# A change to a kernel

A Trainium2 kernel in raw Bass. Each change is traced through the code before it is run; then its result is given, and at the end why.

## The inputs

From the reference program:

~~~python
kernel_name = 'mk_sandwich_d1_jaxref_r8_e04fa8'
_drawn_inputs = setup_inputs
def setup_inputs(seed: int=0):
    np.random.seed(seed)
    _w = jnp.asarray
    def _L0_attn_setup():
        import jax, jax.numpy as jnp
        import numpy as np
        DIM = 256
        HIDDEN = 256
        HEADS = 4
        HD = HIDDEN // HEADS
        EPS = 1e-06
        BATCH = 4
        SEQ = 256
        key = jax.random.key(seed)
        k0, k1, k2, k3 = jax.random.split(key, 4)
        s = 0.02
        x = jax.random.normal(k0, (BATCH, SEQ, DIM), dtype=jnp.float32)
        W_in = jax.random.normal(k1, (HIDDEN, DIM), dtype=jnp.float32) * s
        W_gate = jax.random.normal(k2, (4 * HIDDEN, HIDDEN), dtype=jnp.float32) * s
        b_gate = jnp.zeros((4 * HIDDEN,), dtype=jnp.float32)
        rms_w = jnp.ones((HD,), dtype=jnp.float32)
        W_out = jax.random.normal(k3, (DIM, HIDDEN), dtype=jnp.float32) * s
        return {'x': x, 'W_in': W_in, 'W_gate': W_gate, 'b_gate': b_gate, 'rms_w': rms_w, 'W_out': W_out}
    _L0_attn_in = _L0_attn_setup()
    def _L0_ffn_setup():
        import jax, jax.numpy as jnp
        import numpy as np
        ALPHA = 1.702
        LIMIT = 7.0
        TOP_K = 4
        B, S, H = (1, 128, 256)
        E, D = (16, 256)
        key = jax.random.key(seed)
        ks = jax.random.split(key, 7)
        s = 0.02
        return {'hidden_states': jax.random.normal(ks[0], (B, S, H), dtype=jnp.float32), 'router_weight': jax.random.normal(ks[1], (E, H), dtype=jnp.float32) * s, 'router_bias': jax.random.normal(ks[2], (E,), dtype=jnp.float32) * s, 'gate_up_proj': jax.random.normal(ks[3], (E, H, 2 * D), dtype=jnp.float32) * s, 'gate_up_proj_bias': jax.random.normal(ks[4], (E, 2 * D), dtype=jnp.float32) * s, 'down_proj': jax.random.normal(ks[5], (E, D, H), dtype=jnp.float32) * s, 'down_proj_bias': jax.random.normal(ks[6], (E, H), dtype=jnp.float32) * s}
    _L0_ffn_in = _L0_ffn_setup()
    _d = {'L0_attn_x': _L0_attn_in['x'], 'L0_attn_W_in': _L0_attn_in['W_in'], 'L0_attn_W_gate': _L0_attn_in['W_gate'], 'L0_attn_b_gate': _L0_attn_in['b_gate'], 'L0_attn_rms_w': _L0_attn_in['rms_w'], 'L0_attn_W_out': _L0_attn_in['W_out'], 'L0_ffn_router_weight': _L0_ffn_in['router_weight'], 'L0_ffn_router_bias': _L0_ffn_in['router_bias'], 'L0_ffn_gate_up_proj': _L0_ffn_in['gate_up_proj'], 'L0_ffn_gate_up_proj_bias': _L0_ffn_in['gate_up_proj_bias'], 'L0_ffn_down_proj': _L0_ffn_in['down_proj'], 'L0_ffn_down_proj_bias': _L0_ffn_in['down_proj_bias']}
    _x0 = _d['L0_attn_x']
    _d['L0_attn_x'] = jax.random.normal(jax.random.fold_in(jax.random.key(seed), 1), (16, 256, 256), dtype=_x0.dtype)
    del _x0
    return _d
def setup_inputs(seed=0):
    import zlib
    import numpy as np
    out = dict(_drawn_inputs(seed))
    spreads = {'L0_attn_b_gate': (0.0, 0.1), 'L0_attn_rms_w': (1.0, 0.2)}
    factors = {}
    for name, (base, spread) in spreads.items():
        noise = np.random.default_rng([zlib.crc32(name.encode()), seed]).standard_normal(out[name].shape)
        drawn = base * np.exp(spread * noise) if base else spread * noise
        out[name] = jnp.asarray(drawn.astype(out[name].dtype))
    for name, factor in factors.items():
        out[name] = (out[name] * factor).astype(out[name].dtype)
    return out
~~~

## The kernel

This version passes the check below. Parts that the changes do not touch are left out, as marked.

~~~python
import concourse.bass as bass
from concourse import mybir
from contextlib import ExitStack
import math
import numpy as np
P = 128
BATCH, SEQ, DIM = 16, 256, 256
TOKENS = BATCH * SEQ
HEADS, HD = 4, 64
PAIRS = 2
KT = DIM // P
BLK = 512
# ... lines 13 to 17 left out
E, TOPK, FF = 16, 4, 256
# ... lines 19 to 30 left out
LIMIT, ALPHA = 7.0, 1.702
GLU_TOP = LIMIT * (1.0 + math.tanh(LIMIT * ALPHA / 2))
EXP_LOW = 40
LN_EPS, RMS_EPS = 1e-5, 1e-6
MAGIC = float(0x5F3759DF)
ZIN = 8
PART = 1024
PARTS_GU, PARTS_DN = E * KT * 2 * FF // PART, E * KT * DIM // PART
PARTS = PARTS_GU + PARTS_DN
LATE = 6
AHEAD = 3
EARLY_SPLIT = 8
X_BITS, A_BITS = 11, 9
PER_TURN = 96
C_IDENT, C_HALF, C_IOTA, C_BASE, C_DEST, C_SEL = 0, 128, 130, 146, 162, 178
C_PAD = C_SEL + 8 * P
# ... lines 47 to 53 stand in the diff
    c = np.zeros((P, C_LEN), np.float32)
    p = np.arange(P)
    c[:, C_IDENT:C_IDENT + P] = np.eye(P)
    c[:, C_HALF:C_HALF + 2] = (p[:, None] // HD) == np.arange(2)
    c[:, C_IOTA:C_IOTA + E] = np.arange(E)
    c[:, C_BASE:C_BASE + E] = np.arange(E) * REGION
    c[:, C_DEST:C_DEST + BT * TOPK] = (TOPK * (P * np.arange(BT)[None, :, None] + p[:, None, None])
                                       + np.arange(TOPK)).reshape(P, -1)
    for j in range(BT):
        for q in range(PAIRS):
            for half in range(2):
# ... lines 65 to 70 stand in the diff
    b = np.zeros((P, B_LEN), np.float32)
    b[:, B_TRI:B_TRI + P] = p[:, None] < p
    b[:, B_ONE:B_ONE + P] = 1.0
    return c, b
class Link:
    def __init__(self, eng, sem):
        self.eng, self.sem, self.n, self.turn = eng, sem, 0, 0
    def __call__(self, ins, apart=False):
        ins.then_inc(self.sem, 1)
        self.n += 1
        self.eng.wait_ge(self.sem, self.n + self.turn)
        if apart:
            self.eng.nop(nofuse=True)
    def send(self, ins):
        ins.then_inc(self.sem, 1)
        self.n += 1
        return self.n + self.turn
    def wait(self, count):
        self.eng.wait_ge(self.sem, count)
    def start(self, i, per):
        self.turn, self.per, self.first = i * per, per, self.n
# ... lines 92 to 98 stand in the diff
    ALU = mybir.AluOpType
    ACT = mybir.ActivationFunctionType
    AX = mybir.AxisListType.X
    ds = bass.ds
    ctx = ExitStack()
    with ctx:
        def sb(name, shape, dt=f32):
            return ctx.enter_context(nc.sbuf_tensor(name, shape, dt))
        def sem(name):
            return ctx.enter_context(nc.semaphore(name))
        routed = nc.dram_tensor("routed", [PAD0 + SPARE * P, ROW], f32, kind="Internal").ap()
        routed16 = routed.bitcast(f16)
        expert_out = nc.dram_tensor("expert_out", [ZROWS + (E + SPARE) * P, DIM], f32, kind="Internal").ap()
        X = sb("X", [P, NTILE, DIM])
        W = sb("W", [P, (PARTS + AHEAD) * PART])
        K = sb("K", [P, C_LEN])
        KB = sb("KB", [P, B_LEN], bf16)
        Wd = sb("Wd", [P, NTILE, E])
        sub_own = sb("sub_own", [P, PART])
        Bdn = sb("Bdn", [E, DIM])
        tab_row = sb("tab_row", [1, TILES], i32)
        tab_e = sb("tab_e", [1, TILES], i32)
        tab_pad = sb("tab_pad", [1, E], i32)
        small = sb("small", [P, 1024])
        arena = sb("arena", [P, 11552])
# ... lines 124 to 130 stand in the diff
        def cut(n, parts=P):
            lo = at[0]
            at[0] += n
            assert at[0] <= 11552
            return arena[0:parts, lo:lo + n]
        WcT = cut(KT * GATES).rearrange("p (k g) -> p k g", k=KT)
        WoT = cut(PAIRS * DIM).rearrange("p (k g) -> p k g", k=PAIRS)
        WrT = cut(KT * E).rearrange("p (k g) -> p k g", k=KT)
        xn = cut(BT * DIM).rearrange("p (j d) -> p j d", j=BT)
        xT = cut(KT * BLK).rearrange("p (k t) -> p k t", k=KT)
        stage = at[0]
        g_o = [cut(PAIRS * BLK).rearrange("p (k t) -> p k t", k=PAIRS) for _ in range(2)]
        cell = [cut(PAIRS * BLK).rearrange("p (k t) -> p k t", k=PAIRS) for _ in range(2)]
        WgT = arena[:, stage:stage + KT * GATES].rearrange("p (k g) -> p k g", k=KT)
        WiT = arena[:, stage + KT * GATES:stage + KT * GATES + KT * DIM].rearrange("p (k g) -> p k g", k=KT)
        g_i, g_c, csq, g_f, cn, hT, yn, x2T = [
            W[:, n * PART:(n + 1) * PART].rearrange("p (k t) -> p k t", k=k)
            for n, k in zip((0, 1, *range(PARTS + AHEAD - LATE, PARTS + AHEAD)), (PAIRS,) * 6 + (BT, KT))]
        spread = [arena[:, stage - KT * BLK - BT * DIM + 2 * FF + n * P:
                        stage - KT * BLK - BT * DIM + 2 * FF + (n + 1) * P] for n in range(2)]
        x2 = yn
        junk = cut(PART // 2).bitcast(bf16)
        rows = [cut(BT * ROW).rearrange("p (j d) -> p j d", j=BT) for _ in range(2)]
        rows16 = [r.bitcast(f16) for r in rows]
        at[0] = 0
# ... lines 156 to 160 left out
        up, glu = [[cut(FF) for _ in range(2)] for _ in range(2)]
        sg, act_ = [[cut(FF) for _ in range(NB)] for _ in range(2)]
        yb = [cut(DIM) for _ in range(UN)]
        dst = [m[:, 0:1].bitcast(u32) for m in meta]
        wgt = [m[:, 1:2] for m in meta]
        zz = [cut(2 * DIM).rearrange("p (u d) -> p u d", u=2) for _ in range(2)]
        sT = [cut(BT * P, E) for _ in range(2)]
        ws = [cut(BT * E).rearrange("p (j e) -> p j e", j=BT) for _ in range(2)]
        yz = [cut(BT * DIM).rearrange("p (j d) -> p j d", j=BT) for _ in range(2)]
        zin = [W[:, n * PART:(n + 1) * PART].rearrange("p (k d) -> p k d", k=TOPK) for n in range(ZIN)]
        zs = [W[:, n * PART:(n + 1) * PART].rearrange("p (u k d) -> p u k d", u=2, k=2)
              for n in range(ZIN, ZIN + ZIN // 2)]
        sat = [0]
        def tiny(n, dt=f32, parts=P):
            lo = sat[0]
            sat[0] += n
            assert sat[0] <= 1024
            v = small[0:parts, lo:lo + n]
# ... lines 179 to 185 stand in the diff
        st2 = tiny(BT * 6).rearrange("p (j s) -> p j s", s=6)
        mv2 = tiny(BT * 2).rearrange("p (j s) -> p j s", s=2)
        mv3 = tiny(BT * 2).rearrange("p (j s) -> p j s", s=2)
        mr1 = tiny(NTILE)
        rs = tiny(BT + BT * HEADS)
        r2, mr2, mr3 = tiny(BT), tiny(BT), tiny(BT)
        rT = tiny(P, parts=BT * HEADS)
        top = tiny(BT * 8).rearrange("p (j s) -> p j s", s=8)
        topi = tiny(BT * 8, u32).rearrange("p (j s) -> p j s", s=8)
        logit = tiny(BT * E).rearrange("p (j s) -> p j s", s=E)
        topf = tiny(BT * TOPK).rearrange("p (j s) -> p j s", s=TOPK)
        wexp = tiny(BT * TOPK).rearrange("p (j s) -> p j s", s=TOPK)
        wsum = tiny(BT)
        dest = tiny(BT * TOPK).rearrange("p (j s) -> p j s", s=TOPK)
        slotf = tiny(BT * TOPK).rearrange("p (j s) -> p j s", s=TOPK)
        slot = [tiny(BT * TOPK, i32) for _ in range(2)]
        nt_col, dl_col, end_col = [tiny(1, parts=E) for _ in range(3)]
        cnt_i = tiny(1, i32, parts=E)
        ssq = tiny(PARTS)
        peak, peak_all, expo = tiny(1), tiny(1), tiny(1, i32)
        w_scale = [tiny(1), tiny(1)]
        gu_one, gu_inv, act_scale, y_inv = tiny(1), tiny(1), tiny(1), tiny(1)
        gu_hi, gu_lo, glu_hi, tanh_scale = tiny(1), tiny(1), tiny(1), tiny(1)
        oh = sb("oh", [P, BT, TOPK, E])
        prod = sb("prod", [P, BT, TOPK, E])
        slot_e = sb("slot_e", [P, BT, E])
        chosen = sb("chosen", [P, BT, E], bf16)
        before = sb("before", [P, E], bf16)
        mstep = sb("mstep", [P, E])
        ended = xT[0:E, 0, 0:TILES]
        rowf = xT[0:1, 1, 0:TILES]
        s_const, s_w, s_moe, s_gate = sem("s_const"), sem("s_w"), sem("s_moe"), sem("s_gate")
        s_last = sem("s_last")
        s_late, squared, peak_ready, peak_mm = sem("s_late"), sem("squared"), sem("peak_ready"), sem("peak_mm")
# ... lines 220 to 225 stand in the diff
        xn_ready, xT_mm, xT_ready = sem("xn_ready"), sem("xT_mm"), sem("xT_ready")
        gate_mm, gate_act, f_ready = sem("gate_mm"), sem("gate_act"), sem("f_ready")
        u_ready = sem("u_ready")
        cell_ready, csq_ready, ms_mm = sem("cell_ready"), sem("csq_ready"), sem("ms_mm")
        rms_ready, rT_mm, rT_ready, rb_mm = sem("rms_ready"), sem("rT_mm"), sem("rT_ready"), sem("rb_mm")
        cn_ready, tanh_ready, h_ready = sem("cn_ready"), sem("tanh_ready"), sem("h_ready")
        y_mm, r2_ready, yn_ready = sem("y_mm"), sem("r2_ready"), sem("yn_ready")
        r1_ready, r3_ready = sem("r1_ready"), sem("r3_ready")
        x2_ready, x2T_mm, x2T_ready = sem("x2_ready"), sem("x2T_mm"), sem("x2T_ready")
        log_mm, wdiff, wexp_ready = sem("log_mm"), sem("wdiff"), sem("wexp_ready")
        chosen_ready, rank_mm, before_ready = sem("chosen_ready"), sem("rank_mm"), sem("before_ready")
        slot_ready = sem("slot_ready")
        rows_sent = [sem(f"rows_sent{b}") for b in range(2)]
        rows_free = sem("rows_free")
        v_link = sem("v_link")
        cnt_mm, nt_ready, end_mm, cmp_ready = sem("cnt_mm"), sem("nt_ready"), sem("end_mm"), sem("cmp_ready")
# ... lines 242 to 286 left out
        def source(c):
            return W[:, ds((c + AHEAD) * PART, PART)]
        def halves(c, down):
            both = W16[:, ds(c * (2 * PART), 2 * PART)].rearrange("p (e h x) -> p h e x", e=2 if down else 1, h=2)
            return both[:, 0, :, :], both[:, 1, :, :]
        def on(s0, lag):
            return 0 <= s0 - lag < NBLK
        @block.sync
        def _(sp):
            sp.sem_inc(rows_free, 2)
            sp.sem_inc(low_done, AHEAD)
            sp.sem_inc(squared, 1)
            sp.sem_inc(zz_free, ZIN // 2)
            sp.sem_inc(y2_ready, 2)
            sp.sem_inc(yz_ready, 2)
            def load_x(b):
                sp.dma_start(X[:, BT * b:BT * (b + 1), :], x_v[:, BT * b:BT * (b + 1), :]).then_inc(s_x[b % 2], 16)
            sp.dma_start(WiT, w_in).then_inc(s_gate, 16)
            sp.dma_start(WgT, w_gate).then_inc(s_gate, 16)
            load_x(0)
            sp.dma_start(K[:, :], cst).then_inc(s_const, 16)
# ... lines 308 to 317 stand in the diff
            sp.dma_start(Bdn[:, :], b_dn).then_inc(s_moe, 16)
            sp.wait_ge(s_const, 32)
            spare = routed[PAD0:PAD0 + SPARE * P, :].rearrange("(k p) d -> p k d", p=P)
            sp.dma_start(spare[:, :, 0:ROW - 2], K[:, C_PAD - DIM:C_SPARE - 2].unsqueeze(1).to_broadcast([P, SPARE, ROW - 2])).then_inc(pad_sent, 16)
            sp.dma_start(spare[:, :, ROW - 2:ROW], K[:, C_SPARE:C_TILE].rearrange("p (k d) -> p k d", d=2)).then_inc(pad_sent, 16)
            sp.wait_ge(kb_ready, 1)
            def load_weights(lo, hi, done):
                w, first = (w_gu, 0) if lo < PARTS_GU else (w_dn, PARTS_GU)
                sp.dma_start(W[:, (lo + AHEAD) * PART:(hi + AHEAD) * PART],
# ... lines 327 to 336 stand in the diff
            for c in range(PARTS - LATE, PARTS - 2, 2):
                load_weights(c, c + 2, s_late)
            sp.wait_ge(log_mm, NBLK)
            sp.wait_ge(lo_ready, NBLK)
            load_weights(PARTS - 2, PARTS, s_last)
            sp.wait_ge(tab_ready, 1)
            pad = K[:, C_PAD - DIM:C_SPARE]
            for e in range(E):
                first = sp.value_load(tab_pad[0:1, e:e + 1], min_val=e * REGION, max_val=e * REGION + TOKENS)
                sp.dma_start(routed[ds(first, P), :], pad).then_inc(pad_sent, 16)
            sp.wait_ge(pad_sent, 16 * (E + 2))
            for b in range(2):
                sp.wait_ge(rows_sent[b], 16 * BT * TOPK * NBLK // 2)
            def load_tile(j, u):
                r = sp.value_load(tab_row[0:1, j:j + 1], min_val=0, max_val=PAD0 + (SPARE - 1) * P)
                e = sp.value_load(tab_e[0:1, j:j + 1], min_val=0, max_val=E - 1)
# ... lines 353 to 373 left out
        def _(pe):
# ... lines 375 to 397 left out
            def mean_square(t):
                pe.wait_ge(csq_ready, t + 1)
                for j in range(BT):
                    for q in range(PAIRS):
                        last = mm(PS[:, 6, HEADS * j + 2 * q:HEADS * j + 2 * q + 2], csq[:, q, j * P:(j + 1) * P],
                                  K[:, C_HALF:C_HALF + 2], start=True, stop=True)
# ... lines 404 to 407 left out
            def rms_spread(t, later):
# ... lines 409 to 411 left out
                for q in range(PAIRS):
                    for j in range(BT):
                        lo = C_SEL + (j * PAIRS + q) * P
                        last = mm(PS[:, 4 + q, j * P:(j + 1) * P], K[0:BT * HEADS, lo:lo + P], rT,
                                  start=True, stop=True)
                last.then_inc(rb_mm, 1)
            def out_product(t):
                pe.wait_ge(h_ready, t + 1)
                for j in range(BT):
                    for q in range(PAIRS):
                        last = mm(PS[:, 4 + j // 2, (j % 2) * DIM:(j % 2 + 1) * DIM], hT[:, q, j * P:(j + 1) * P],
                                  WoT[:, q, :], start=(q == 0), stop=(q == PAIRS - 1))
                last.then_inc(y_mm, 1)
            def transposes_x2(t):
                pe.wait_ge(x2_ready, t + 1)
                for k in range(KT):
                    for j in range(BT):
                        last = nc.tensor.transpose(PS[:, k, j * P:(j + 1) * P], x2[:, j, k * P:(k + 1) * P], ident)
                    last.then_inc(x2T_mm, 1)
            def logits(t, later):
# ... lines 432 to 438 stand in the diff
                        last = mm(PS[:, 7, E * j:E * (j + 1)], x2T[:, k, j * P:(j + 1) * P], WrT[:, k, :],
                                  start=(k == 0), stop=(k == KT - 1))
                last.then_inc(log_mm, 1)
            def ranks(t):
                pe.wait_ge(chosen_ready, t + 1)
                pe.wait_ge(before_ready, t + 1)
                R = PS[:, 7, 256:256 + BT * E].rearrange("p (j e) -> p j e", e=E)
                mm(R, triB, chosen[:, :, :], start=True, stop=False)
                mm(R, oneB, before[:, :].unsqueeze(1).to_broadcast([P, BT, E]), start=False, stop=False)
                for j in range(BT - 1):
                    last = mm(R[:, j + 1:BT, :], oneB,
                              chosen[:, j:j + 1, :].to_broadcast([P, BT - 1 - j, E]),
                              start=False, stop=(j == BT - 2))
                last.then_inc(rank_mm, 1)
            def peaks(which):
                pe.wait_ge(peak_ready, which + 1)
                nc.tensor.transpose(PS[:, 2, which * P:(which + 1) * P], spread[which], ident).then_inc(peak_mm, 1)
            def step(s, s0, i=None):
                new, mid, old = on(s0, 0), on(s0, 1), on(s0, 2)
                for c in range(CHUNKS):
# ... lines 459 to 461 left out
                        gates(s, c, s0 > 0)
                    if c == 1 and mid:
                        mean_square(s - 1)
                    if c == 3 and mid:
                        rms_transpose(s - 1)
                    if c == 3 and s0 == NBLK:
                        pe.wait_ge(gate_act, 8 * NBLK)
                        peaks(0)
                    if c == 3 and mid:
                        rms_spread(s - 1, s0 > 1)
                    if c == 3 and old:
                        transposes_x2(s - 2)
                    if c == 4 and old:
                        logits(s - 2, s0 > 2)
                    if c == 4 and mid:
                        out_product(s - 1)
# ... lines 478 to 484 stand in the diff
            steps(pe, step)
            pe.wait_ge(before_ready, NBLK + 1)
            mm(PS[0:1, 0, 0:E], KB[:, B_ONE:B_ONE + 1], before[:, :], start=True, stop=True)
            mm(PS[0:E, 1, 0:1], before[:, :], KB[:, B_ONE:B_ONE + 1], start=True, stop=True).then_inc(cnt_mm, 1)
            pe.wait_ge(nt_ready, 1)
            mm(PS[0:E, 2, 0:1], K[0:E, C_TRI16:C_TRI16 + E], nt_col, start=True, stop=True).then_inc(end_mm, 1)
            pe.wait_ge(cmp_ready, 1)
            mm(PS[0:1, 3, 0:TILES], K[0:E, C_TRI16 + E - 1:C_TRI16 + E], ended, start=True, stop=True)
            mm(PS[0:1, 4, 0:TILES], dl_col, ended, start=True, stop=True).then_inc(tab_mm, 1)
            pe.wait_ge(tab_ready, 1)
            peaks(1)
            pe.wait_ge(low_done, PARTS + AHEAD)
            def gate_up(j, e):
                acc = PS[:, j % 4, :]
                pe.wait_ge(xq_in[j % UN], 16 * (j // UN + 1))
                w = W16[:, ds(e * (2 * PART), 2 * PART)]
                for k in range(KT):
                    hi, lo = [w[:, h * PART + k * 2 * FF:h * PART + (k + 1) * 2 * FF] for h in range(2)]
# ... lines 503 to 512 left out
            def down(j, e):
# ... lines 514 to 517 left out
                w = W16[:, ds(e * PART + PARTS_GU * 2 * PART, PART)]
                for k in range(KT):
                    hi, lo = [w[:, h * PART // 2 + k * DIM:h * PART // 2 + (k + 1) * DIM] for h in range(2)]
# ... lines 521 to 557 left out
        def _(act):
            def copy(o, i, **kw):
                return nc.scalar.activation(o, i, ACT.Copy, **kw)
            for n in range(2):
                for m in range(KT):
                    act.wait_ge(wc_mm, 2 * n + m + 1)
                    copy(WcT[:, m, n * 512:(n + 1) * 512], PS[:, 2 * n + m, :]).then_inc(wc_copy, 1)
            def evac_x(t):
                for k in range(KT):
                    act.wait_ge(xT_mm, 2 * t + (k + 1))
                    copy(xT[:, k, :], PS[:, k, :]).then_inc(xT_ready, 1)
            def gate_chunk(t, c, s0):
# ... lines 570 to 580 left out
                if c == 5:
                    act.wait_ge(gate_act, 8 * t + 6)
                    copy(g_f, g_f, bias=0.5, scale=0.5).then_inc(f_ready, 1)
# ... lines 584 to 596 left out
            def row_high(t, par):
                act.wait_ge(x2_ready, t + 1)
                act.wait_ge(rows_free, t + 1)
                copy(rows16[par][:, :, 0:DIM], x2, scale=float(2 ** X_BITS)).then_inc(hi_ready, 1)
# ... lines 601 to 605 left out
            def rms_row(t):
                act.wait_ge(rT_mm, t + 1)
                copy(rT, PS[0:BT * HEADS, 6, P:2 * P]).then_inc(rT_ready, 1)
# ... lines 609 to 619 left out
            def evac_x2(t):
                for k in range(KT):
                    act.wait_ge(x2T_mm, 2 * t + (k + 1))
                    copy(x2T[:, k, :], PS[:, k, :]).then_inc(x2T_ready, 1)
# ... lines 624 to 626 left out
            def squares(c):
                act.wait_ge(squared, c + 1)
                nc.scalar.activation(junk, source(c), ACT.Square, accum_out=ssq[:, ds(c, 1)]).then_inc(squared, 1)
            def high(c, down):
                act.wait_ge(low_done, c + 1)
                hi, lo = halves(c, down)
                nc.scalar.activation(hi, source(c).rearrange("p (e x) -> p e x", e=2 if down else 1), ACT.Copy,
                                     scale=w_scale[down]).then_inc(high_done, 1)
            def step(s, s0, i=None):
# ... lines 636 to 640 left out
                for c in range(CHUNKS):
# ... lines 642 to 658 left out
                    if c == 1 and on(s0, -1):
                        if s0 < 2:
                            act.wait_ge(r1_ready, s0 + 2)
                        norm_x(s + 1)
                    if c == 3 and mid:
                        rms_row(s - 1)
                    if c == 3 and old:
                        norm_x1(s - 2)
                    if c == 4 and s0 == NBLK + 1:
                        for part in (4, 5):
                            high(part, 0)
                    if c == 5 and old:
                        row_high(s - 2, s0 % 2)
                        weights_exp(s - 2)
                    if c == 5 and s0 == NBLK + 1:
                        for part in range(6, EARLY_SPLIT):
# ... lines 675 to 681 stand in the diff
                    act.wait_ge(s_down, 16 * (PARTS - LATE - PARTS_GU) // 2)
                    for c in range(PARTS_GU, PARTS - LATE):
                        squares(c)
            act.wait_ge(r1_ready, 1)
            norm_x(0)
            evac_x(0)
            act.wait_ge(half_b, 1)
            steps(act, step)
            act.wait_ge(s_last, 16)
            for c in range(PARTS - 2, PARTS):
                squares(c)
            with act.Fori(0, (PARTS_GU - EARLY_SPLIT) // 4) as i:
                for n in range(EARLY_SPLIT, EARLY_SPLIT + 4):
                    high(4 * i + n, 0)
            act.wait_ge(scale_ready, 2)
            with act.Fori(0, PARTS_DN // 4) as i:
                for n in range(PARTS_GU, PARTS_GU + 4):
                    high(4 * i + n, 1)
            def tile_step(j):
                if 0 <= j - A_LAG < TILES:
                    t = j - A_LAG
                    act.wait_ge(aT_mm, t + 1)
                    copy(ah[t % 2], PS[:, 4 + t % 2, 0:FF].rearrange("p (k t) -> p k t", k=KT),
                         scale=act_scale).then_inc(ah_ready, 1)
                if j >= D_LAG:
# ... lines 707 to 712 left out
                    copy(yb[u], PS[:, 6 + t % 2, 0:DIM], scale=wgt[u]).then_inc(y2_ready, 1)
                if j < TILES:
                    act.wait_ge(gu_mm, j + 1)
                    nc.scalar.activation(sg[j % NB], PS[:, j % 4, 0:FF], ACT.Tanh, scale=tanh_scale).then_inc(sg_ready, 1)
# ... lines 717 to 720 left out
            def stage_weights(g, b):
                copy(ws[b], Wd[:, ds(BT * g, BT), :]).then_inc(ws_ready, 1)
            def evac_weights(g, b):
                act.wait_ge(sT_mm, g + 1)
                copy(sT[b], PS[0:E, b, :]).then_inc(sT_ready, 1)
# ... lines 726 to 744 left out
        def _(pool):
# ... lines 746 to 748 left out
                    pool.nop(nofuse=True)
            def scatter(t):
                b = t % 2
                per = BT * TOPK // 2
                pool.wait_ge(slot_ready, t + 1)
                pool.wait_ge(lo_ready, t + 1)
                for jk in range(BT * TOPK):
                    lane = jk % 2
                    if (t or jk >= 2) and t < NBLK - 2:
                        pool.wait_ge(rows_sent[lane], 16 * (per * t + jk // 2))
                    idx = slot[b][:, jk:jk + 1].bitcast(u32)
                    pool.indirect_dma_start(routed, bass.IndirectOffsetOnAxis(ap=idx, axis=0),
                                            rows[b][:, jk // TOPK, :], None).then_inc(rows_sent[lane], 16)
                for lane in range(2):
                    pool.wait_ge(rows_sent[lane], 16 * per * (t + 1))
                pool.sem_inc(rows_free, 1)
# ... lines 765 to 772 stand in the diff
                u = j % UN
                pool.wait_ge(meta_in[u], 16 * (j // UN + 1))
                pool.wait_ge(y2_ready, j + 3)
                pool.indirect_dma_start(expert_out, bass.IndirectOffsetOnAxis(ap=dst[u], axis=0),
                                        yb[u], None).then_inc(y_sent[u], 16)
            def pair_sums(n, u, i):
                wait(z_in[u], 16 * i + 16)
                if u % 2 == 0:
                    wait(zz_free, (ZIN // 2) * i + (u // 2 + 1))
                pool.tensor_tensor(zs[u // 2][:, u % 2], zin[u][:, 0:2, :], zin[u][:, 2:4, :], ALU.add).then_inc(zs_ready, 1)
            with pool.Fori(0, NTILE // ZIN) as i:
                for u in range(ZIN):
                    pair_sums(ZIN * i + u, u, i)
        @block.vector
        def _(dve):
            v = nc.vector
            L = Link(dve, v_link)
            def newton(w, o, last=None):
                a, b, y, s = na[:, 0:w], nb_[:, 0:w], ny[:, 0:w], nv[:, 0:w]
                L(v.tensor_scalar(a.bitcast(i32), s.bitcast(i32), 1, None, ALU.logical_shift_right))
                L(v.tensor_scalar(y.bitcast(i32), a.bitcast(i32), -1.0, MAGIC, ALU.mult, ALU.add))
                for n in range(3):
                    L(v.tensor_tensor(a, y, y, ALU.mult))
                    L(v.scalar_tensor_tensor(b, a, -0.5, s, ALU.mult, ALU.mult))
                    (last if last and n == 2 else L)(
                        v.scalar_tensor_tensor(y if n < 2 else o, b, 1.5, y, ALU.add, ALU.mult))
            v.memset(before[:, :], 0.0).then_inc(before_ready, 1)
            def stats_x(place):
                for j in range(BT):
                    last = v.bn_stats(st2[:, j, :], X[:, ds(place + j, 1), :].rearrange("p n d -> p (n d)"))
                L(last, True)
                for j in range(BT):
                    last = v.bn_aggr(mv2[:, j, :], st2[:, j, :])
                L(last)
                L(v.tensor_copy(mv1[:, ds(place, BT), :], mv2))
            def norms_x(lo, hi):
                L(v.tensor_scalar(nv[:, 0:hi - lo], mv1[:, lo:hi, 1], LN_EPS, None, ALU.add))
                newton(hi - lo, r1[:, lo:hi])
                v.scalar_tensor_tensor(mr1[:, lo:hi], mv1[:, lo:hi, 0], -1.0, r1[:, lo:hi], ALU.mult,
                                       ALU.mult).then_inc(r1_ready, 1)
# ... lines 813 to 821 stand in the diff
            dve.wait_ge(s_x[1], 16)
            stats_x(BT)
            norms_x(BT, 2 * BT)
            with dve.Fori(1, NBLK // 2) as i:
                L.start(i - 1, 6)
                for b in range(2):
                    dve.wait_ge(s_x[b], 16 * i + 16)
                    dve.nop(nofuse=True)
                    stats_x(2 * BT * i + BT * b)
            L.stop(NBLK // 2 - 1)
            def scan(t, par):
                dve.wait_ge(gate_act, 8 * t + 4)
                L(v.tensor_tensor(g_i, g_i, g_c, ALU.mult))
                dve.sem_inc(u_ready, 1)
                dve.wait_ge(f_ready, t + 1)
                for q in range(PAIRS):
                    for b in range(BLK // SEQ):
                        w = slice(b * SEQ, (b + 1) * SEQ)
                        last = v.tensor_tensor_scan(cell[par][:, q, w], g_f[:, q, w], g_i[:, q, w], 0.0,
                                                    ALU.mult, ALU.add)
                last.then_inc(cell_ready, 1)
            def stats(src, mv, eps):
# ... lines 844 to 850 left out
                L(v.tensor_scalar(nv[:, 0:BT], mv[:, :, 1], eps, None, ALU.add))
            def residual(t):
                Xb = X[:, ds(BT * t, BT), :]
                dve.wait_ge(yn_ready, t + 1)
                L(v.tensor_tensor(Xb, Xb, yn, ALU.add))
                v.memset(x2[:, :, DIM - 1:DIM], 1.0)
                stats(lambda j: X[:, ds(BT * t + j, 1), :].rearrange("p n d -> p (n d)"), mv3, LN_EPS)
            def block_norms(t, mid, old):
                if not old:
                    L(v.memset(nv[:, 0:BT], 1.0))
                if mid:
                    dve.wait_ge(ms_mm, t + 1)
                    L(v.tensor_scalar(nv[:, BT:BT + BT * HEADS], PS[:, 6, 0:BT * HEADS], 1.0 / HD, RMS_EPS,
                                      ALU.mult, ALU.add))
# ... lines 865 to 875 left out
            def y_norm(done=r2_ready):
# ... lines 877 to 880 left out
                n = L.send(v.tensor_scalar(y.bitcast(i32), a.bitcast(i32), -1.0, MAGIC, ALU.mult, ALU.add))
                for turn in range(3):
# ... lines 883 to 890 left out
                    n = L.send(v.scalar_tensor_tensor(r2 if turn == 2 else y, b, 1.5, y, ALU.add, ALU.mult))
# ... lines 892 to 897 left out
            def hidden(t, par):
                dve.wait_ge(tanh_ready, t + 1)
                v.scalar_tensor_tensor(hT, g_o[par], 1.0, cn, ALU.add, ALU.mult).then_inc(h_ready, 1)
            JK = [P, BT, TOPK, E]
            def choose(t, par):
# ... lines 903 to 910 left out
                v.tensor_tensor(wexp, top[:, :, 0:TOPK], top[:, :, 0:1].to_broadcast([P, BT, TOPK]),
                                ALU.subtract).then_inc(wdiff, 1)
                L(v.tensor_copy(topf, topi[:, :, 0:TOPK]))
                L(v.tensor_tensor(oh[:, :, :, :], K[:, C_IOTA:C_IOTA + E].unsqueeze(1).unsqueeze(1).to_broadcast(JK),
                                  topf.unsqueeze(3).to_broadcast(JK), ALU.is_equal))
                with nc.allow_low_precision("counts up to four are exact in bfloat16"):
                    v.tensor_reduce(chosen[:, :, :], oh[:, :, :, :].rearrange("p j k e -> p j e k"), AX,
                                    ALU.add).then_inc(chosen_ready, 1)
            def row_low(t, par):
                dve.wait_ge(hi_ready, t + 1)
                v.scalar_tensor_tensor(rows16[par][:, :, DIM:2 * DIM], x2, float(2 ** X_BITS),
                                       rows16[par][:, :, 0:DIM], ALU.mult, ALU.subtract).then_inc(lo_ready, 1)
            def row_tails(t, par):
                def product(src):
                    return L.send(v.tensor_tensor(prod[:, :, :, :], oh[:, :, :, :], src.unsqueeze(3).to_broadcast(JK),
                                                  ALU.mult))
                def total(o):
                    return L.send(v.tensor_reduce(o, prod[:, :, :, :].rearrange("p j k e -> p j e k"), AX, ALU.add))
# ... lines 929 to 931 left out
                m = L.send(v.tensor_reduce(wsum, wexp, AX, ALU.add))
# ... lines 933 to 940 left out
                L.send(v.tensor_scalar(dest, dest, float(TOPK * BLK), None, ALU.add))
                n = L.send(v.tensor_tensor(wexp, wexp, wsum.unsqueeze(2).to_broadcast([P, BT, TOPK]), ALU.mult))
# ... lines 943 to 953 left out
            def slots(t, par):
                dve.wait_ge(rank_mm, t + 1)
                L(v.tensor_tensor(slot_e[:, :, :], PS[:, 7, 256:256 + BT * E].rearrange("p (j e) -> p j e", e=E),
                                  K[:, C_BASE:C_BASE + E].unsqueeze(1).to_broadcast([P, BT, E]), ALU.add))
                L(v.tensor_tensor(prod[:, :, :, :], oh[:, :, :, :],
                                  slot_e[:, :, :].unsqueeze(2).to_broadcast(JK), ALU.mult))
                L(v.tensor_reduce(slotf, prod[:, :, :, :], AX, ALU.add))
                v.tensor_copy(slot[par].rearrange("p (j k) -> p j k", k=TOPK), slotf).then_inc(slot_ready, 1)
                L(v.tensor_reduce(mstep[:, :], chosen[:, :, :].rearrange("p j e -> p e j"), AX, ALU.add))
                v.tensor_tensor(before[:, :], before[:, :], mstep[:, :], ALU.add).then_inc(before_ready, 1)
# ... lines 964 to 969 left out
            def scales(which):
                lo, hi = ((0, PARTS_GU), (PARTS_GU, PARTS))[which]
                dve.wait_ge(squared, hi + 1)
                L(v.tensor_reduce(peak, ssq[:, lo:hi], AX, ALU.max))
                v.tensor_copy(spread[which], peak.to_broadcast([P, P])).then_inc(peak_ready, 1)
# ... lines 975 to 977 left out
                L(v.tensor_scalar(expo, expo, 1, None, ALU.add))
                L(v.tensor_scalar(expo, expo, 1, None, ALU.logical_shift_right))
                L(v.tensor_scalar(expo, expo, EXP_LOW, None, ALU.max))
                def power(o, sign, exponent):
                    return v.tensor_scalar(o.bitcast(i32), expo, sign * 2.0 ** 23, exponent * 2.0 ** 23, ALU.mult, ALU.add)
# ... lines 983 to 997 left out
            def low(c, down):
# ... lines 999 to 1001 left out
                v.scalar_tensor_tensor(lo, source(c).rearrange("p (e x) -> p e x", e=2 if down else 1), w_scale[down],
                                       hi, ALU.mult, ALU.subtract).then_inc(low_done, 1)
# ... lines 1004 to 1045 left out
            L(v.tensor_tensor(tab_pad[:, :], PS[0:1, 0, 0:E], K[0:1, C_BASE:C_BASE + E], ALU.add))
            L(v.tensor_scalar(cnt_i, PS[0:E, 1, 0:1], float(P - 1), None, ALU.add))
            L(v.tensor_scalar(cnt_i, cnt_i, 7, None, ALU.logical_shift_right))
            L(v.tensor_copy(nt_col, cnt_i))
            v.tensor_scalar(dl_col, nt_col, -float(P), float(REGION), ALU.mult, ALU.add).then_inc(nt_ready, 1)
# ... lines 1051 to 1053 left out
            v.tensor_scalar(ended, K[0:E, C_TILE:C_TILE + TILES], end_col, None, ALU.is_ge).then_inc(cmp_ready, 1)
            low(EARLY_SPLIT - 1, 0)
            dve.wait_ge(tab_mm, 1)
            L(v.scalar_tensor_tensor(rowf, K[0:1, C_TILE:C_TILE + TILES], float(P), PS[0:1, 4, 0:TILES],
                                     ALU.mult, ALU.add))
# ... lines 1059 to 1061 left out
            for c in range(EARLY_SPLIT, PARTS_GU):
                low(c, 0)
            with dve.Fori(0, PARTS_DN // 4) as i:
                for n in range(PARTS_GU, PARTS_GU + 4):
                    low(4 * i + n, 1)
            def a_low(j):
                dve.wait_ge(ah_ready, j + 1)
                v.scalar_tensor_tensor(al[j % 2], PS[:, 4 + j % 2, 0:FF].rearrange("p (k t) -> p k t", k=KT),
                                       act_scale, ah[j % 2], ALU.mult, ALU.subtract).then_inc(al_ready, 1)
            def tile_step(j):
                if 0 <= j - A_LAG < TILES:
                    a_low(j - A_LAG)
                if j < TILES:
# ... lines 1075 to 1077 left out
                    L.send(v.tensor_scalar(up[j % 2], acc[:, FF:2 * FF], gu_hi, gu_lo, ALU.min, ALU.max))
                    L(v.scalar_tensor_tensor(glu[j % 2], sg[b], 1.0, acc[:, 0:FF], ALU.add, ALU.mult))
                    v.scalar_tensor_tensor(act_[b], glu[j % 2], glu_hi, up[j % 2], ALU.min, ALU.mult).then_inc(act_ready, 1)
            tiles(tile_step)
            def sum_pairs(g, b, h):
# ... lines 1083 to 1085 left out
                v.tensor_tensor(zz[h], zs[2 * b + h][:, :, 0, :], zs[2 * b + h][:, :, 1, :],
                                ALU.add).then_inc(zz_ready, 1)
            def add_z(g, b):
                dve.wait_ge(yz_ready, g + 3)
                for u in range(BT):
                    Xu = X[:, ds(BT * g + u, 1), :]
                    last = v.tensor_tensor(Xu, Xu, yz[b][:, u:u + 1, :], ALU.add)
# ... lines 1093 to 1107 left out
                sum_pairs(0, 0, h)
            group(0, 0, first=True)
            with dve.Fori(0, NBLK // 2 - 1) as i:
                L.start(i, 28)
                group(2 * i + 1, 1)
                group(2 * i + 2, 0)
            L.stop(NBLK // 2 - 1)
            group(NBLK - 1, 1, last=True)
            list(add_z(NBLK - 1, 1))
def kernel(**inputs):
    import concourse.bacc as bacc
    from concourse.bass_utils import run_bass_kernel_spmd
    a = {n: np.asarray(inputs[n]) for n in inputs}
    def tiles_of(w):
        return np.ascontiguousarray(w.reshape(-1, P, w.shape[-1]).transpose(1, 0, 2))
    order = (3, 0, 1, 2)
# ... lines 1124 to 1140 stand in the diff
        "x": np.ascontiguousarray(a["L0_attn_x"].reshape(TOKENS, DIM)),
        "w_in": tiles_of(a["L0_attn_W_in"]),
        "w_gate": tiles_of(wg.T),
# ... lines 1144 to 1153 stand in the diff
        "cstb": cstb,
    }
    nc = bacc.Bacc("TRN2", target_bir_lowering=False, num_devices=1)
    f32 = mybir.dt.float32
    args = [nc.dram_tensor(n, v.shape, f32, kind="ExternalInput").ap() for n, v in arrays.items()]
    out = nc.dram_tensor("out", [TOKENS, DIM], f32, kind="ExternalOutput").ap()
    build(nc, *args, out)
    r = run_bass_kernel_spmd(nc, [arrays], core_ids=[0])
    return r.results[0]["out"].reshape(BATCH, SEQ, DIM)
~~~

## The check

Each version is built for the chip and then run in the instruction-level simulator with its race detector on. The run must end, and the outputs must be finite and agree with the reference within bounds. A version can fail by a data race, a semaphore race, a deadlock, NaN or inf, wrong values, a read of memory that it has not written, or a refusal by the build. The simulator fills memory that was never written with NaN and refuses most reads of bytes that still belong to an earlier tile. The race detector takes semaphore waits and drains, with what follows from them, as order. Queue order serves between TensorE's matmuls and transposes, except in the row-tile case below; on another engine it does not order a compute instruction's write after an earlier compute instruction's read, whatever the distance. It also counts as data races, when nothing orders them, two engines on one PSUM bank and 32-partition quadrant, reads included; two matmuls from different row tiles of one tiling mode into one bank and quadrant; and two Pool instructions in which different Q7 cores both read or both write the same 16 partitions, the cores being counted from each operand's start partition. A wait on an engine's compute instruction covers its earlier compute instructions. Most reads of SBUF or PSUM bytes last written under another tensor's name are refused, padding included.

## Change 1, to the kernel above

~~~diff
--- before.py
+++ after.py
@@ -47,7 +47,8 @@
 C_SPARE = C_PAD + 2 * E
 C_TILE = C_SPARE + 2 * SPARE
 C_TRI16 = C_TILE + TILES
-C_LEN = C_TRI16 + E
+C_LAST = C_TRI16 + E
+C_LEN = C_LAST + 1
 B_TRI, B_ONE = 0, 128
 B_LEN = 256
 def constants():
@@ -65,6 +66,7 @@
                 lo = C_SEL + (j * PAIRS + q) * P + half * HD
                 c[j * HEADS + 2 * q + half, lo:lo + HD] = 1.0
     c[:, C_TILE:C_TILE + TILES] = np.arange(TILES)
+    c[P - 1, C_LAST] = 1.0
     c[:E, C_TRI16:C_TRI16 + E] = np.arange(E)[:, None] <= np.arange(E)
     c.view(np.int32)[:, C_PAD:C_SPARE:2] = ZROWS + P * np.arange(E) + p[:, None]
     c.view(np.int32)[:, C_SPARE:C_TILE:2] = ZROWS + P * (E + np.arange(SPARE)) + p[:, None]
@@ -92,7 +94,7 @@
     def stop(self, turns):
         assert self.n - self.first == self.per, (self.n - self.first, self.per)
         self.n, self.turn = self.first + self.per * turns, 0
-def build(nc, x, w_in, w_gate, b_gate, rms_w, w_out, w_router, w_rsub, w_gu, w_sub, w_dn, b_dn,
+def build(nc, x, w_in, w_gate, b_gate, rms_w, w_out, w_router, b_router, w_gu, b_gu, w_dn, b_dn,
           cst, cstb, out):
     f32, bf16, f16 = mybir.dt.float32, mybir.dt.bfloat16, mybir.dt.float16
     i32, u32 = mybir.dt.int32, mybir.dt.uint32
@@ -124,7 +126,8 @@
         PS = ctx.enter_context(nc.psum_tensor("PS", [P, 8, 512], f32))
         W16 = W[:, :].bitcast(f16)
         KBf = W[:, 0:B_LEN]
-        sub = [sub_own[:, :], W[:, 2 * PART:3 * PART]]
+        sub = [b.rearrange("p (e x) -> p e x", e=2) for b in (sub_own[:, :], W[:, 2 * PART:3 * PART])]
+        last_rows = w_gu[P - 1:P, :].rearrange("o (e k x) -> o e k x", e=E, k=KT)[:, :, KT - 1, :]
         ident = K[:, C_IDENT:C_IDENT + P]
         triB, oneB = KB[:, B_TRI:B_TRI + P], KB[:, B_ONE:B_ONE + P]
         at = [0]
@@ -179,7 +182,7 @@
             return v if dt == f32 else v.bitcast(dt)
         bG = tiny(CHUNKS)
         rmsw = tiny(1)
-        r_sub = tiny(KT * E).rearrange("p (k e) -> p k e", k=KT)
+        r_sub = tiny(E)
         mv1 = tiny(NTILE * 2).rearrange("p (j s) -> p j s", s=2)
         r1 = tiny(NTILE)
         nv, na, nb_, ny = tiny(NTILE), tiny(NTILE), tiny(NTILE), tiny(NTILE)
@@ -220,6 +223,7 @@
         scale_ready, high_done, low_done = sem("scale_ready"), sem("high_done"), sem("low_done")
         s_x = [sem(f"s_x{b}") for b in range(2)]
         sub_in, sub_done = [sem(f"sub_in{b}") for b in range(2)], sem("sub_done")
+        bias_in, ones_added = sem("bias_in"), sem("ones_added")
         s_down, wr_ready = sem("s_down"), sem("wr_ready")
         hi_ready, lo_ready = sem("hi_ready"), sem("lo_ready")
         wc_mm, wc_copy, half_b, kb_ready = sem("wc_mm"), sem("wc_copy"), sem("half_b"), sem("kb_ready")
@@ -308,10 +312,12 @@
             load_x(1)
             sp.dma_start(KBf, cstb).then_inc(s_const, 16)
             sp.dma_start(WoT, w_out).then_inc(s_w, 16)
-            sp.dma_start(WrT, w_router).then_inc(s_w, 16)
+            sp.dma_start(WrT[:, 0, :], w_router[:, 0, :]).then_inc(s_w, 16)
+            sp.dma_start(WrT[0:P - 1, 1, :], w_router[0:P - 1, 1, :]).then_inc(s_w, 16)
+            sp.dma_start(WrT[P - 1:P, 1, :], b_router[P - 1:P, :]).then_inc(s_w, 16)
             sp.dma_start(bG, b_gate).then_inc(s_w, 16)
             sp.dma_start(rmsw, rms_w).then_inc(s_w, 16)
-            sp.dma_start(r_sub, w_rsub).then_inc(s_w, 16)
+            sp.dma_start(r_sub, w_router[P - 1:P, KT - 1, :].to_broadcast([P, E])).then_inc(s_w, 16)
             for b in range(2, NBLK):
                 sp.wait_ge(s_x[b % 2], 16 * (b // 2))
                 load_x(b)
@@ -327,10 +333,14 @@
                              w[:, (lo - first) * PART:(hi - first) * PART]).then_inc(done, 16)
             for c in range(0, PARTS_GU, 2):
                 load_weights(c, c + 2, s_moe)
-            for e in range(E):
-                if e >= 2:
-                    sp.wait_ge(sub_done, e - 1)
-                sp.dma_start(sub[e % 2], w_sub[:, e * PART:(e + 1) * PART]).then_inc(sub_in[e % 2], 16)
+            sp.wait_ge(s_moe, 16 * (1 + PARTS_GU // 2))
+            sp.dma_start(W[P - 1:P, AHEAD * PART:(AHEAD + PARTS_GU) * PART]
+                         .rearrange("o (e k x) -> o e k x", e=E, k=KT)[:, :, KT - 1, :],
+                         b_gu.rearrange("(o e) x -> o e x", o=1)).then_inc(bias_in, 16)
+            for n in range(E // 2):
+                if n >= 2:
+                    sp.wait_ge(sub_done, 4 * (n - 1))
+                sp.dma_start(sub[n % 2], last_rows[:, 2 * n:2 * n + 2, :].to_broadcast([P, 2, 2 * FF])).then_inc(sub_in[n % 2], 16)
             for c in range(PARTS_GU, PARTS - LATE, 2):
                 load_weights(c, c + 2, s_down)
             sp.wait_ge(y_mm, NBLK)
@@ -432,7 +442,7 @@
                 if later:
                     pe.wait_ge(slot_ready, t)
                 if not later:
-                    pe.wait_ge(wr_ready, 1)
+                    pe.wait_ge(wr_ready, 2)
                 pe.wait_ge(x2T_ready, 2 * t + 2)
                 for j in range(BT):
                     for k in range(KT):
@@ -478,7 +488,7 @@
                     if c == 6 and old:
                         ranks(s - 2)
             pe.wait_ge(s_const, 32)
-            pe.wait_ge(s_w, 16 * 5)
+            pe.wait_ge(s_w, 16 * 7)
             pe.wait_ge(wc_copy, 4)
             transposes_x(0)
             pe.wait_ge(kb_ready, 1)
@@ -675,7 +685,7 @@
                             high(part, 0)
                     if i is not None and c == 4:
                         if s0 == 3:
-                            act.wait_ge(sub_done, E)
+                            act.wait_ge(ones_added, 1)
                         for n in range(4):
                             squares(4 * s + (n - 12))
                 if s0 == NBLK - 1:
@@ -765,8 +775,16 @@
             for e in range(E):
                 if e == 0:
                     pool.wait_ge(s_moe, 16 * (1 + PARTS_GU // 2))
-                pool.wait_ge(sub_in[e % 2], 16 * (e // 2 + 1))
-                pool.tensor_tensor(source(e), source(e), sub[e % 2], ALU.subtract).then_inc(sub_done, 1)
+                if e % 2 == 0:
+                    pool.wait_ge(sub_in[e // 2 % 2], 16 * (e // 4 + 1))
+                for k, rows_k in ((0, P), (1, P - 1)):
+                    w = source(e)[0:rows_k, k * 2 * FF:(k + 1) * 2 * FF]
+                    pool.tensor_tensor(w, w, sub[e // 2 % 2][0:rows_k, e % 2, :], ALU.subtract).then_inc(sub_done, 1)
+            pool.wait_ge(bias_in, 16)
+            pool.wait_ge(sub_done, 2 * E)
+            up_rows = (W[P - 32:P, AHEAD * PART:(AHEAD + PARTS_GU) * PART]
+                       .rearrange("p (e k h x) -> p e k h x", e=E, k=KT, h=2)[:, :, KT - 1, 1, :])
+            pool.tensor_scalar(up_rows, up_rows, K[P - 32:P, C_LAST:C_LAST + 1], None, ALU.add).then_inc(ones_added, 1)
             for t in range(NBLK):
                 scatter(t)
             for j in range(TILES):
@@ -813,9 +831,10 @@
             dve.wait_ge(s_x[0], 16)
             stats_x(0)
             norms_x(0, BT)
-            dve.wait_ge(s_w, 16 * 5)
+            dve.wait_ge(s_w, 16 * 7)
             v.tensor_scalar(bG[:, 4:8], bG[:, 4:8], 0.5, None, ALU.mult).then_inc(half_b, 1)
-            v.tensor_tensor(WrT, WrT, r_sub, ALU.subtract).then_inc(wr_ready, 1)
+            v.tensor_tensor(WrT[:, 0, :], WrT[:, 0, :], r_sub, ALU.subtract).then_inc(wr_ready, 1)
+            v.tensor_tensor(WrT[0:P - 1, 1, :], WrT[0:P - 1, 1, :], r_sub[0:P - 1, :], ALU.subtract).then_inc(wr_ready, 1)
             dve.wait_ge(s_const, 32)
             v.tensor_copy(KB[:, :], KBf).then_inc(kb_ready, 1)
             L(v.tensor_copy(dest, K[:, C_DEST:C_DEST + BT * TOPK].rearrange("p (j k) -> p j k", k=TOPK)))
@@ -1124,17 +1143,6 @@
     wg = a["L0_attn_W_gate"].reshape(PAIRS, 2, 4, HD, DIM)[:, :, order].transpose(2, 0, 1, 3, 4).reshape(GATES, DIM)
     bg = a["L0_attn_b_gate"].reshape(PAIRS, 2, 4, HD)[:, :, order].transpose(2, 0, 1, 3).reshape(CHUNKS, P)
     gu = a["L0_ffn_gate_up_proj"].reshape(E, KT, P, FF, 2).transpose(2, 0, 1, 4, 3)
-    bgu = a["L0_ffn_gate_up_proj_bias"].reshape(E, FF, 2).transpose(0, 2, 1)
-    sub = np.empty((P, E, KT, 2, FF), np.float32)
-    sub[:] = gu[P - 1, :, KT - 1][None, :, None]
-    sub[P - 1, :, KT - 1, 0], sub[P - 1, :, KT - 1, 1] = 0.0, -1.0
-    gu = gu.copy()
-    gu[P - 1, :, KT - 1] = bgu
-    wr = tiles_of(a["L0_ffn_router_weight"].T)
-    rsub = np.empty((P, KT, E), np.float32)
-    rsub[:] = wr[P - 1, KT - 1]
-    rsub[P - 1, KT - 1] = 0.0
-    wr[P - 1, KT - 1] = a["L0_ffn_router_bias"]
     dn = a["L0_ffn_down_proj"].reshape(E, KT, P, DIM).transpose(2, 0, 1, 3)
     cst, cstb = constants()
     arrays = {
@@ -1144,10 +1152,10 @@
         "b_gate": np.ascontiguousarray(bg.T),
         "rms_w": np.ascontiguousarray(np.tile(a["L0_attn_rms_w"], 2).reshape(P, 1)),
         "w_out": tiles_of(a["L0_attn_W_out"].T),
-        "w_router": wr,
-        "w_rsub": rsub,
+        "w_router": tiles_of(a["L0_ffn_router_weight"].T),
+        "b_router": np.ascontiguousarray(np.broadcast_to(a["L0_ffn_router_bias"], (P, E))),
         "w_gu": np.ascontiguousarray(gu).reshape(P, -1),
-        "w_sub": sub.reshape(P, -1),
+        "b_gu": np.ascontiguousarray(a["L0_ffn_gate_up_proj_bias"].reshape(E, FF, 2).transpose(0, 2, 1)).reshape(E, 2 * FF),
         "w_dn": np.ascontiguousarray(dn).reshape(P, -1),
         "b_dn": np.ascontiguousarray(a["L0_ffn_down_proj_bias"]),
         "cst": cst,
~~~

### Trace

1. Hunks in order.
   - `C_LAST` adds one column to `K`, with 1.0 in row 127 only.
   - `build` takes `b_router` and `b_gu` in place of `w_rsub` and `w_sub`.
   - `sub` becomes two [128, 2, 512] views, and `last_rows` is a DRAM view of `w_gu`.
   - `r_sub` shrinks from 32 to 16 columns.
   - Semaphores `bias_in` and `ones_added` are new.
   - Sync splits the `WrT` load in three and broadcasts `r_sub`.
   - Sync adds a bias DMA into row 127 of `W` and eight broadcast loads in place of sixteen.
   - PE waits `wr_ready` 2 and `s_w` 112. ACT waits `ones_added` 1.
   - Pool issues 32 subtracts and one `tensor_scalar`. DVE issues two router subtracts.
   - The host code drops its preparation of the replaced rows.

2. Host order and shapes. The `arrays` order ends `w_router, b_router, w_gu, b_gu, w_dn, b_dn, cst, cstb`, which matches the signature. `w_router` is [128, 2, 16], `b_router` [128, 16], `w_gu` [128, 16384] and `b_gu` [16, 512]. `b_gu` is laid out (e, h, x), as each k-half of `w_gu` is. The shapes agree.

3. `s_w` count. The increments come from `WoT`, `WrT[:, 0]`, `WrT[0:127, 1]`, `WrT[127:128, 1]`, `bG`, `rmsw` and `r_sub`: seven, so 112. Both printed waits ask for `16 * 7`, the full count. The Trainium skill's DMA page says only the full sum shows that all data landed. Whether a left-out line also waits on `s_w` cannot be seen. The three `WrT` destinations are disjoint, so their mutual order does not matter.

4. Router arithmetic. The old code subtracted weight row 255 (partition 127, k=1) everywhere except at [127, 1], which held the bias with 0 subtracted. Now k=0 subtracts on 128 partitions and k=1 on 0..126, while [127, 1] holds the bias from the DMA. The values are equal. Could PE read `WrT` after only one subtract? `wr_ready` reaches 2 only after both, and PE waits for 2.

5. Bias DMA against weight loads. PARTS_GU = 16·2·512/1024 = 16, so eight double loads plus `Bdn` give `s_moe` = 144. Sync waits `16 * (1 + 8)` = 144 before writing row 127, so the earlier writes of those bytes have landed. Destination and source are both [1, 16, 512].

6. Does the bias DMA race the Pool subtracts, which start on the same `s_moe` value? For k=0, Pool touches columns 0..511 of each part on 128 partitions, while the DMA touches columns 512..1023. For k=1, Pool has `rows_k` = 127, partitions 0..126. The byte sets are disjoint. Both `sub` and `W` operands start at partition 0, so the core assignment is uniform.

7. Substrate buffers by hand.
   - n=0 fills `sub[0]` and n=1 fills `sub[1]` with no wait.
   - n=2 waits `sub_done` 4, which is e=0 and e=1 with two subtracts each. These are exactly the readers of n=0.
   - n=5 waits 16 (e=0..7), covering n=3, which held e=6 and e=7. n=7 waits 24, covering n=5, which held e=10 and e=11.
   - Pool at e=0 waits `sub_in[0]` 16, at e=2 `sub_in[1]` 16, at e=4 `sub_in[0]` 32, and at e=14 `sub_in[1]` 64 (14//4+1 = 4). Four loads per semaphore match.
   
   Could two loads share a semaphore in flight? n=2 is issued only after Pool consumed n=0, so each wait has one set of increments that can meet it.

8. Contents. `last_rows` takes partition 127, k=1 of each expert from DRAM, which nothing modifies. `sub[..][:, e % 2, :]` is expert e, since n = e//2. The old `sub` held that same row for both k.
   `sub[1]` sits in part 2 of `W`. `KBf` uses part 0, `g_i` and `g_c` parts 0 and 1, and the other attention buffers parts 21 up. The destination is free at this time.

9. The `tensor_scalar`. `up_rows` covers partitions 96..127, k=1, h=1, shape [32, 16, 256], inside the 16384 columns. The pointer scalar is [32, 1] from the same partitions, 0 except on 127. Row 127 becomes bias + 1, as before by subtracting -1. Rows 96..126 gain 0.0. The gate half keeps its bias. All operands are SBUF, which suits GpSimd, and the start 96 is a quadrant start.

10. Pool core overlap. Counted from the start partition, partitions 96..127 here belong to cores 0 and 1, while the subtracts used cores 6 and 7. Is that a stale read or a double write? The GPSIMD page of the Trainium skill says consecutive Pool instructions are no barrier between cores. The code has `pool.wait_ge(sub_done, 2 * E)` first, and 16 experts times 2 gives exactly 32. `pool.wait_ge(bias_in, 16)` covers row 127. For the later `pair_sums`, the update reaches ACT through `ones_added` before the squares, conversions and expert products on which `z_in` depends.

11. Is `K` loaded when Pool reads `C_LAST`? Pool itself has no printed `s_const` wait. Sync waits `s_const` 32, both constant loads, before issuing the weight loads. Pool's `s_moe` 144 and `bias_in` 16 need increments issued after that. The order follows from the waits.

12. Readers of the finished weights. ACT waits `ones_added` 1 at s0 == 3, before `squares(0)`. That increment sits on the Pool instruction, behind its waits on `sub_done` 32 and `bias_in` 16. So the subtracts, the bias and the add are all covered, and so are the `sub[1]` reads before conversion reuses part 2. DVE `low` comes through ACT and PE signals downstream.

13. Deadlock. Sync blocks on `s_moe` and then `sub_done`. Pool needs only `s_moe`, `sub_in` and `bias_in`, and the bias DMA is issued before the substrate loads. None of these depends on a block step, and ACT waits later. No cycle is found.

14. Space. `X` 32768, `W` 110592, `arena` 46208, `small` 4096, `sub_own` 4096, `Wd` 2048, `oh` and `prod` 2048, `Bdn` 1024, `KB` 512, `slot_e`, `chosen`, `before`, `mstep` 480: 203872 bytes without `K` and the tables. Usable is about 212992, leaving 9120. `K` holds 1234 + 16 columns plus TILES and SPARE terms, at least 5000 bytes, and TILES and SPARE are in left-out lines. Growth is one float, at most a 32-byte rounding step. `small` is fixed in size and its use falls by 16 floats.

15. Forecast. The riskiest new access is the Pool add on partitions 96..127, with a changed core mapping. It is closed by `pool.wait_ge(sub_done, 2 * E)` and `pool.wait_ge(bias_in, 16)`. What stays open is a hidden `s_w` waiter or the unformed space total. A pass is expected, with unchanged values.

Verdict before the run: it passes the check (chance of passing: 88 in 100).

### Result

The version failed with a data race.

~~~text
RaceCondition: Serialization hazard (Pool instruction with Q7 core 0 reading SBUF partitions 96-111 then Pool instruction with Q7 core 6 reading SBUF partitions 96-111): the earlier instruction is Pool instruction #38 and engine Pool is only synchronized with Pool instructions through #37 when the current instruction issues; two Q7 cores both reading, or both writing, the same 16 SBUF partitions at the same time can corrupt data and hang the Pool engine (seen on trn2 hardware). Make the Pool engine wait for the earlier instruction's completion before it issues the current one.
Earlier instruction:
I-18839 :  PL TensorScalarPtr wait:S[sub_done]>=32 out=[dt.float32@W_set+2658048:[[27648, 32], [1024, 16], [1, 256]]] in=[dt.float32@W_set+2658048:[[27648, 32], [1024, 16], [1, 256]], dt.float32@K_set+138418:[[1427, 32], [1, 1]]] op0=AluOpType.add reverse0=False op1=AluOpType.bypass reverse1=False apply_transpose=False is_tensor_scalar_addr=False is_scalar_tensor_tensor=False is_tensor_tensor_scan=False negate_second_output=False  update:S[ones_added]++1
Current instruction:
I-18844 :  PL DMACopy out=[dt.float32@routed_set:[[288, 69632], [1, 288]]] in=[dt.float32@arena_set+9248:[[11552, 128], [1, 288]], dt.uint32@small_set+677:[[1024, 128], [1, 1]], R[Pool_last_index_18842]] queue=qPoolDynamic mode=Copy oob_is_err=True cce_op=AluOpType.bypass single_packet=False ant_dge_precooked=False  update:S[rows_sent0]+=16
~~~

## Trying a fix

The earlier instruction is the Pool add into `up_rows`: 32 partitions starting at 96, so Q7 core 0, counted from that start, reads 96-111. The current one is a 128-partition scatter DMA out of `arena`, incrementing `rows_sent0`; counted from partition 0, core 6 reads 96-111. The change's `pool.tensor_scalar(up_rows, ...)` set this off. Its wait on `sub_done` 32 covers only the subtracts before it, through #37; nothing makes Pool wait for the add, #38, before `scatter(0)`. `slot_ready` and `lo_ready` do not follow it, and only ACT waits on `ones_added`. Pool needs a wait for that increment or an explicit drain before its first scatter DMA. Straight after the add, one wait covers every later scatter. The subtracts all start at partition 0 and need none among themselves.

~~~diff
--- before.py
+++ after.py
@@ -786,4 +786,5 @@
                        .rearrange("p (e k h x) -> p e k h x", e=E, k=KT, h=2)[:, :, KT - 1, 1, :])
             pool.tensor_scalar(up_rows, up_rows, K[P - 32:P, C_LAST:C_LAST + 1], None, ALU.add).then_inc(ones_added, 1)
+            pool.wait_ge(ones_added, 1)
             for t in range(NBLK):
                 scatter(t)
~~~

The only increment of `ones_added` sits on the add, so the wait orders its completion before the first scatter and all later Pool work. It cannot deadlock: the add depends on `sub_done` and `bias_in`, both supplied before any block result is needed, and no count is consumed. Space is unchanged. What weighs against a pass is a second fault in the later weight conversion or tile phase that the first one hid. Chance of passing: 90 in 100.

The patched version passed the check.

The run confirms that waiting on `ones_added` right after the add orders it before the scatters, and that no second fault the check sees lay behind it; the patched version was not run on a chip. The patch cures the fault. It gives up only what Pool could have begun between the add's issue and its completion, and keeps the whole change. No printed Pool line shows the same slip.

## Why change 1 failed

The rule that decides the case comes from the check and the message: two Pool instructions that no wait or drain orders conflict when different Q7 cores both read, or both write, the same 16 partitions, whatever the buffers, with cores counted from each operand's start partition. In the kernel before the change the printed subtracts started at partition 0, so they shared the scatter's core map.

For a chip, the message says the overlap can corrupt data and hang the Pool engine, seen on trn2. The GPSIMD page of the Trainium skill says consecutive Pool instructions are no barrier between cores.

The trace in hindsight. Step 10 went wrong. It found that the add uses cores 0 and 1 where a partition-0 operand uses cores 6 and 7, and quoted the wait that protects the earlier side. For the later side it jumped to `pair_sums` and skipped the immediate neighbour, `for t in range(NBLK): scatter(t)`.

The printed `scatter` showed the gap: its index column `slot[b][:, jk:jk + 1]` spans all partitions from 0, the lane wait is skipped at `t` = 0 for the first two `jk`, and neither remaining wait carries the add's completion. ACT meets `ones_added` at `s0 == 3`, after block 0's `row_high` at `s0` = 2, too late to order that block.

Step 15 repeated the error: `pool.wait_ge(sub_done, 2 * E)` and `pool.wait_ge(bias_in, 16)` close only what comes before the add. The counts in steps 3, 5 and 7 and the byte sum in step 14 hold on recount, and the patched version passed with them unchanged.

To carry over. When a Pool instruction is added whose operands start at a nonzero partition, compare its core map with the Pool instructions before and after it, a Pool-issued DMA included, even where the buffers are unrelated and not only with the nearest one. Where different cores both read, or both write, the same 16 partitions, a wait that carries the earlier instruction's completion, or an explicit drain, must stand between the two; one that is already there is enough.
